# A change to a kernel

A Trainium2 kernel in Tile for eight cores. Each change is traced through the code before it is run; then its result is given, and at the end why.

## The kernel

This version passes the check below.

~~~python
import concourse.bass as bass
from concourse import mybir
from concourse.libnrt import PhysicalAddress, get_dma_mask_from_physical
from concourse.masks import make_identity
from concourse.replica_groups import logical_to_physical_core_id
BF = mybir.dt.bfloat16
F16 = mybir.dt.float16
F32 = mybir.dt.float32
U16 = mybir.dt.uint16
ALU = mybir.AluOpType
ACT = mybir.ActivationFunctionType
AX = mybir.AxisListType
WOFF = 130.0
AOFF = 1536.0
EPS = 1e-5
def input_shard_spec():
    ax = ("core_a", "core_b", "hbm")
    return {
        "x": (None, ax, None),
        "ctx_2048": (None, ax, None),
        "L0_xattn_ssm_kernel": (ax, None),
        "L0_xattn_D": (ax,),
    }
def kernel(tc, ins, outs):
    with tc.sbuf_pool(name="sb", bufs=1) as sb, \
            tc.psum_pool(name="psA", bufs=4) as psA, \
            tc.psum_pool(name="psT", bufs=2) as psT, \
            tc.psum_pool(name="psB", bufs=1) as psB:
        with tc.manual_schedule():
            y, every, col, cc = body(tc, ins, sb, psA, psT, psB)
        finish(tc, outs[0], y, every, col, cc)
def body(tc, ins, sb, psA, psT, psB):
    nc = tc.nc
    V, S, G, T = nc.vector, nc.scalar, nc.gpsimd, nc.tensor
    def st(shape, dt, name):
        return sb.tile(shape, dt, name=name)
    kp = st([1, 2, 384], BF, "kp")
    xr = st([128, 256], BF, "xr")
    kr = st([128, 256], BF, "kr")
    gg = st([128, 4], BF, "gg")
    M = st([128, 2, 256], BF, "M")
    wT = [st([128, 2, 1024], BF, "wgT"), st([128, 2, 1024], BF, "wuT"), st([128, 8, 256], BF, "wdT")]
    wnames = ["L0_ffn_w_gate", "L0_ffn_w_up", "L0_ffn_w_down"]
    ident = st([128, 128], BF, "ident")
    G.dma_start(out=xr[:], in_=ins["x"][:, :, :].rearrange("b m l -> m b l"))
    make_identity(nc, ident[:])
    G.dma_start(out=gg[:, 0:1], in_=ins["g_xattn"][:].partition_broadcast(128))
    def load_w(k, hf):
        nc.sync.dma_start_transpose(out=wT[k][:, :, hf * 512:(hf + 1) * 512],
                                    in_=ins[wnames[k]][hf * 512:(hf + 1) * 512, :])
    V.memset(kp[:, :, 0:128], 0.0)
    nc.sync.dma_start(out=kp[0:1, :, 128:384], in_=ins["L0_xattn_ssm_kernel"][:, :].unsqueeze(0))
    nc.sync.dma_start(out=kr[:], in_=ins["ctx_2048"][:, :, :].rearrange("b m l -> m b l"))
    nc.sync.dma_start(out=gg[:, 2:4], in_=ins["L0_xattn_D"][:].partition_broadcast(128))
    load_w(0, 0)
    load_w(0, 1)
    load_w(1, 0)
    load_w(1, 1)
    nc.sync.dma_start_transpose(out=wT[2][:], in_=ins[wnames[2]][:, :])
    identh = st([128, 128], F16, "identh")
    ones = st([128, 128], F32, "ones")
    cst = st([128, 5], F32, "cst")
    onec = st([128, 1], BF, "onec")
    negc = st([128, 1], BF, "negc")
    tg = st([128, 2], F32, "tg")
    wu_ = st([128, 1], F32, "wu_")
    dsc = st([128, 2], F32, "dsc")
    C = st([128, 2, 257], BF, "C")
    Dd = st([128, 2, 128], BF, "Dd")
    wsrc = st([128, 512], BF, "wsrc")
    V.memset(cst[:, 0:1], -0.5)
    V.memset(cst[:, 1:2], -WOFF)
    V.memset(cst[:, 2:3], -AOFF)
    V.memset(cst[:, 3:4], AOFF)
    V.memset(cst[:, 4:5], WOFF)
    S.activation(wu_[:], cst[:, 0:1], ACT.Sigmoid)
    kap = kp[:, :, :]
    for h in range(2):
        (S, G)[h].dma_start(out=M[:, h, :], in_=bass.AP(
            kap.tensor, kap.offset + 128 + 384 * h, [list(kap.ap[0]), [-1, 128], [1, 256]]))
    V.memset(wsrc[:], 0.0)
    V.memset(negc[:], -WOFF)
    V.memset(onec[:], 1.0)
    V.memset(ones[:], 1.0 / 262144.0)
    V.memset(C[:], -1.0 / 256.0)
    V.memset(C[:, :, 256:257], 1.0 / 256.0)
    misc = psB.tile([128, 512], F32, name="misc")
    def warm(n, cols=128):
        for _ in range(n):
            T.matmul(misc[:, 512 - cols:512], lhsT=wsrc[:, 0:128], rhs=wsrc[:, 0:cols], start=True, stop=True)
    warm(9, 256)
    s6 = st([128, V.BN_STATS_DIM], F32, "s6")
    mv1 = st([128, V.BN_AGGR_DIM], F32, "mv1")
    rs1 = st([128, 1], F32, "rs1")
    rt1 = st([128, 1], F32, "rt1")
    kT = st([128, 2, 128], BF, "kT")
    xTr = st([128, 2, 128], BF, "xTr")
    qT = st([128, 2, 128], BF, "qT")
    qn = st([128, 256], BF, "qn")
    kv = st([128, 2, 2, 8, 8, 8], BF, "kv")
    S.copy(dsc[:], gg[:, 2:4])
    for lb in range(2):
        V.tensor_tensor(out=C[:, lb, lb * 128:(lb + 1) * 128], in0=C[:, lb, lb * 128:(lb + 1) * 128], in1=ident[:], op=ALU.add)
    V.tensor_copy(identh[:], ident[:])
    V.bn_stats(s6[:], xr[:])
    kTp = psT.tile([128, 2, 128], BF, name="tp", tag="tp")
    for s in range(2):
        T.transpose(kTp[:, s, :], kr[:, s * 128:(s + 1) * 128], ident[:])
    xTp = psT.tile([128, 2, 128], BF, name="tp", tag="tp")
    for s in range(2):
        T.transpose(xTp[:, s, :], xr[:, s * 128:(s + 1) * 128], ident[:])
    V.bn_aggr(mv1[:], s6[:])
    for hh in range(2):
        V.tensor_scalar(out=Dd[:, hh, :], in0=ident[:], scalar1=dsc[:, hh:hh + 1], scalar2=None, op0=ALU.mult)
    S.copy(kT[:], kTp[:])
    S.copy(xTr[:], xTp[:])
    S.activation(tg[:, 0:1], gg[:, 0:1], ACT.Tanh)
    G.tensor_scalar(out=rs1[:], in0=mv1[:, 1:2], scalar1=1.0, scalar2=EPS, op0=ALU.mult, op1=ALU.add)
    G.tensor_tensor(out=rs1[:], in0=rs1[:], in1=cst[:, 0:1], op=ALU.pow)
    G.tensor_tensor(out=rt1[:], in0=rs1[:], in1=tg[:, 0:1], op=ALU.mult)
    warm(6)
    def mk_kv(E, s, h):
        a = kT[:, s, h * 64:(h + 1) * 64].rearrange("p (i b) -> p i b", i=8)
        E.tensor_tensor(
            out=kv[:, s, h], in0=a.unsqueeze(2).to_broadcast([128, 8, 8, 8]),
            in1=a.unsqueeze(1).to_broadcast([128, 8, 8, 8]), op=ALU.mult)
    x1 = psB.tile([128, 257], F32, name="x1")
    mk_kv(V, 0, 0)
    for s in range(2):
        T.matmul(x1[:], lhsT=xTr[:, s, :], rhs=C[:, s, :], start=(s == 0), stop=False)
    mk_kv(V, 0, 1)
    V.tensor_scalar(out=qn[:], in0=xr[:], scalar1=mv1[:, 0:1], scalar2=rt1[:], op0=ALU.subtract, op1=ALU.mult)
    mk_kv(V, 1, 0)
    mk_kv(G, 1, 1)
    G.dma_start(out=gg[:, 1:2], in_=ins["g_ffn"][:].partition_broadcast(128))
    every = st([128, 8, 256], BF, "every")
    P = st([128, 2, 8, 2, 64], BF, "P")
    Y = {}
    for lb, h in ((0, 0), (0, 1), (1, 0), (1, 1)):
        Y[lb, h] = psA.tile([128, 8, 8, 8], F32, name="Y", tag="Y")
    for h in range(2):
        T.matmul(Y[0, h][:], lhsT=Dd[:, h, :], rhs=kv[:, 0, h], start=True, stop=False)
    qTp = psT.tile([128, 2, 128], BF, name="tp", tag="tp")
    warm(2)
    for s in range(2):
        T.transpose(qTp[:, s, :], qn[:, s * 128:(s + 1) * 128], ident[:])
    for h in range(2):
        T.matmul(Y[0, h][:], lhsT=M[:, h, 0:128], rhs=kv[:, 0, h], start=False, stop=True)
    part = st([128, 6], F32, "part")
    junk = st([128, 2048], BF, "junk")
    junk2 = st([128, 256], BF, "junk2")
    wq = [st([128, 2, 1024], BF, "wgq"), st([128, 2, 1024], BF, "wuq"), st([128, 8, 256], BF, "wdq")]
    ws = [st([128, 1], F32, f"ws{k}") for k in range(3)]
    wi = [st([128, 1], F32, f"wi{k}") for k in range(3)]
    wv = [st([128, 2048], BF, f"wv{k}") for k in range(3)]
    wa = st([128, 1024], BF, "wa")
    wflat = [wT[k][:].rearrange("p a b -> p (a b)") for k in range(3)]
    qflat = [wq[k][:].rearrange("p a b -> p (a b)") for k in range(3)]
    def absum(k, hf):
        if k < 2:
            a = wT[k][:, :, hf * 512:(hf + 1) * 512]
        else:
            a = wT[k][:, hf * 4:(hf + 1) * 4, :]
        o = junk[:, hf * 1024:(hf + 1) * 1024].rearrange("p (a b) -> p a b", a=a.shape[1])
        S.activation(o, a, ACT.Abs, accum_out=part[:, 2 * k + hf:2 * k + hf + 1])
    def tot_mm(k):
        T.matmul(misc[:, 2 * k:2 * k + 2], lhsT=ones[:], rhs=part[:, 2 * k:2 * k + 2], start=True, stop=True)
    def tot_scale(k):
        V.tensor_scalar(out=ws[k][:], in0=misc[:, 2 * k:2 * k + 1], scalar1=misc[:, 2 * k + 1:2 * k + 2], scalar2=EPS,
                        op0=ALU.add, op1=ALU.add)
    def tot_recip(k):
        V.reciprocal(wi[k][:], ws[k][:])
    def round_(k, E=None, lo=0, hi=2048):
        (E or V).tensor_scalar(out=wv[k][:, lo:hi], in0=wflat[k][:, lo:hi], scalar1=wi[k][:], scalar2=WOFF, op0=ALU.mult, op1=ALU.add)
    def clip_(k, c=None, n=None):
        o, i = wq[k][:], wv[k][:].rearrange("p (a b) -> p a b", a=2)
        if c is not None:
            o, i = o[:, c, :], i[:, c, :]
        else:
            o, i = o[:, :, n * 512:(n + 1) * 512], i[:, :, n * 512:(n + 1) * 512]
        V.tensor_scalar(out=o, in0=i, scalar1=WOFF - 1, scalar2=WOFF + 1, op0=ALU.max, op1=ALU.min)
    def qmult(lb, h, i0=0, i1=8, src=None):
        q = qT[:, lb, h * 64:(h + 1) * 64].rearrange("p (i b) -> p i b", i=8)[:, i0:i1]
        V.tensor_tensor(out=P[:, lb, i0:i1, h, :].rearrange("p i (j b) -> p i j b", j=8),
                        in0=(src if src is not None else Y[lb, h])[:, i0:i1],
                        in1=q.unsqueeze(2).to_broadcast([128, i1 - i0, 8, 8]), op=ALU.mult)
    def x1_mm(lb, i0=0, i1=8, last=False):
        for i in range(i0, i1):
            T.matmul(x1[:], lhsT=P[:, lb, i].rearrange("p h x -> p (h x)"), rhs=C[:, lb, :],
                     start=False, stop=(last and i == i1 - 1))
    absum(0, 0)
    V.tensor_copy(qT[:], qTp[:])
    qmult(0, 0)
    for h in range(2):
        T.matmul(Y[1, h][:], lhsT=Dd[:, h, :], rhs=kv[:, 1, h], start=True, stop=False)
        T.matmul(Y[1, h][:], lhsT=M[:, h, 128:256], rhs=kv[:, 0, h], start=False, stop=False)
        T.matmul(Y[1, h][:], lhsT=M[:, h, 0:128], rhs=kv[:, 1, h], start=False, stop=True)
    absum(0, 1)
    qmult(0, 1)
    tot_mm(0)
    x1_mm(0)
    qmult(1, 0)
    absum(1, 0)
    tot_scale(0)
    qmult(1, 1, 0, 4)
    tot_recip(0)
    round_(0, G, 0, 1024)
    x1_mm(1, 0, 4)
    qmult(1, 1, 4, 8)
    round_(0, G, 1024, 2048)
    x1_mm(1, 4, 8, last=True)
    absum(1, 1)
    rs2 = st([128, 1], F32, "rs2")
    ssq = st([128, 1], F32, "ssq")
    mean = st([128, 1], F32, "mean")
    x1s = st([128, 256], F32, "x1s")
    am = st([128, 1], F32, "am")
    am2 = st([128, 1], F32, "am2")
    a2 = st([128, 1], F32, "a2")
    sx = st([128, 1], F32, "sx")
    xq = st([128, 256], F16, "xq")
    xT = st([128, 2, 128], BF, "xT")
    V.tensor_reduce(out=am[:], in_=x1[:, 0:256], axis=AX.X, op=ALU.max, apply_absolute_value=True)
    V.tensor_scalar(out=am2[:], in0=am[:], scalar1=EPS ** 1.5, scalar2=1.0 / 127.0, op0=ALU.max, op1=ALU.mult)
    V.reciprocal(a2[:], am2[:])
    S.activation(junk2[:], x1[:, 0:256], ACT.Square, accum_out=ssq[:])
    V.tensor_scalar(out=xq[:], in0=x1[:, 0:256], scalar1=a2[:], scalar2=AOFF, op0=ALU.mult, op1=ALU.add)
    clip_(0, c=0)
    warm(14)
    tot_mm(1)
    tot_scale(1)
    xqp = psT.tile([128, 2, 128], F16, name="tp", tag="tp")
    for s in range(2):
        T.transpose(xqp[:, s, :], xq[:, s * 128:(s + 1) * 128], identh[:])
    S.activation(xT[:], xqp[:], ACT.Identity, bias=cst[:, 2:3])
    warm(5)
    clip_(0, c=1)
    tot_recip(1)
    G.tensor_scalar(out=rs2[:], in0=ssq[:], scalar1=1.0 / 256.0, scalar2=EPS, op0=ALU.mult, op1=ALU.add)
    G.tensor_tensor(out=rs2[:], in0=rs2[:], in1=cst[:, 0:1], op=ALU.pow)
    round_(1)
    absum(2, 0)
    fg = st([128, 1], F32, "fg")
    fu = st([128, 1], F32, "fu")
    fi = st([128, 1], F32, "fi")
    cu = st([128, 1], F32, "cu")
    bg = st([128, 1], F32, "bg")
    G.tensor_tensor(out=sx[:], in0=am2[:], in1=rs2[:], op=ALU.mult)
    G.tensor_tensor(out=fg[:], in0=sx[:], in1=ws[0][:], op=ALU.mult)
    for c in range(2):
        T.matmul(misc[:, 8:9], lhsT=xT[:, c, :], rhs=negc[:], start=(c == 0), stop=(c == 1))
    S.activation(bg[:], misc[:, 8:9], ACT.Identity, scale=fg[:])
    S.copy(cu[:], misc[:, 8:9])
    G.tensor_tensor(out=fu[:], in0=sx[:], in1=ws[1][:], op=ALU.mult)
    h = st([128, 2, 512], F32, "h")
    sig = st([128, 2, 512], F32, "sig")
    gps, ups = [], []
    def ffn_mm(k, n, lst):
        p = psA.tile([128, 512], F32, name="Y", tag="Y")
        for c in range(2):
            T.matmul(p[:], lhsT=xT[:, c, :], rhs=wq[k][:, c, n * 512:(n + 1) * 512], start=(c == 0), stop=(c == 1))
        lst.append(p)
    ffn_mm(0, 0, gps)
    ffn_mm(0, 1, gps)
    S.activation(sig[:, 0, :], gps[0][:], ACT.Sigmoid, bias=bg[:], scale=fg[:])
    clip_(1, n=0)
    clip_(1, n=1)
    S.activation(sig[:, 1, :], gps[1][:], ACT.Sigmoid, bias=bg[:], scale=fg[:])
    ffn_mm(1, 0, ups)
    V.tensor_scalar(out=wa[:].bitcast(U16), in0=wflat[2][:, 1024:2048].bitcast(U16), scalar1=0x7FFF, scalar2=None, op0=ALU.bitwise_and)
    for k in range(8):
        T.matmul(misc[:, 6:7], lhsT=wa[:, k * 128:(k + 1) * 128], rhs=onec[:], start=(k == 0), stop=(k == 7))
    S.copy(part[:, 5:6], misc[:, 6:7])
    ffn_mm(1, 1, ups)
    tot_mm(2)
    hm = st([128, 2], F32, "hm")
    hA = st([128, 1], F32, "hA")
    hs = st([128, 1], F32, "hs")
    ah = st([128, 1], F32, "ah")
    fl = st([128, 1], F32, "fl")
    V.reciprocal(fi[:], fu[:])
    for n in range(2):
        V.scalar_tensor_tensor(out=h[:, n, :], in0=ups[n][:], scalar=cu[:], in1=sig[:, n, :], op0=ALU.add, op1=ALU.mult)
        V.tensor_reduce(out=hm[:, n:n + 1], in_=h[:, n, :], axis=AX.X, op=ALU.max, apply_absolute_value=True)
        if n == 0:
            tot_scale(2)
            V.tensor_scalar(out=fl[:], in0=fi[:], scalar1=EPS, scalar2=hm[:, 0:1], op0=ALU.mult, op1=ALU.max)
            tot_recip(2)
            V.tensor_scalar(out=hA[:], in0=fl[:], scalar1=1.0 / 127.0, scalar2=None, op0=ALU.mult)
            round_(2, G, 0, 1024)
            S.activation(wv[2][:, 1024:2048], wflat[2][:, 1024:2048], ACT.Identity, scale=wi[2][:], bias=cst[:, 4:5])
    S.activation(tg[:, 1:2], gg[:, 1:2], ACT.Tanh)
    S.copy(mean[:], x1[:, 256:257])
    S.activation(x1s[:], x1[:, 0:256], ACT.Identity, bias=mean[:])
    V.scalar_tensor_tensor(out=hs[:], in0=hm[:, 1:2], scalar=1.0 / 127.0, in1=hA[:], op0=ALU.mult, op1=ALU.max)
    V.reciprocal(ah[:], hs[:])
    for hf in range(2):
        S.activation(qflat[2][:, hf * 1024:(hf + 1) * 1024], wv[2][:, hf * 1024:(hf + 1) * 1024], ACT.Sign, bias=cst[:, 1:2])
    col = tc.collective(replica_groups=[list(range(8))], shared_outs=[every[:]], sems=1)
    cc = col.__enter__()
    c1 = st([128, 1], F32, "c1")
    c2 = st([128, 1], F32, "c2")
    c3 = st([128, 1], F32, "c3")
    G.tensor_tensor(out=c1[:], in0=fu[:], in1=ws[2][:], op=ALU.mult)
    G.tensor_tensor(out=c2[:], in0=c1[:], in1=tg[:, 1:2], op=ALU.mult)
    G.tensor_tensor(out=c3[:], in0=c2[:], in1=hs[:], op=ALU.mult)
    hq = st([128, 8, 128], F16, "hq")
    hT = st([128, 8, 128], BF, "hT")
    dn = psB.tile([128, 257], F32, name="x1")[:, 0:256]
    V.tensor_scalar(out=hq[:, 0:4, :].rearrange("p a b -> p (a b)"), in0=h[:, 0, :], scalar1=ah[:], scalar2=AOFF,
                    op0=ALU.mult, op1=ALU.add)
    V.tensor_scalar(out=hq[:, 4:8, :].rearrange("p a b -> p (a b)"), in0=h[:, 1, :], scalar1=ah[:], scalar2=AOFF,
                    op0=ALU.mult, op1=ALU.add)
    warm(30)
    for n in range(2):
        hp = psT.tile([128, 4, 128], F16, name="tp", tag="tp")
        for k in range(4):
            T.transpose(hp[:, k, :], hq[:, n * 4 + k, :], identh[:])
        V.tensor_scalar(out=hT[:, n * 4:(n + 1) * 4, :], in0=hp[:], scalar1=AOFF, scalar2=None, op0=ALU.subtract)
    for c in range(8):
        T.matmul(dn, lhsT=hT[:, c, :], rhs=wq[2][:, c, :], start=(c == 0), stop=(c == 7))
    y = st([128, 256], BF, "y")[:]
    V.scalar_tensor_tensor(out=y, in0=dn, scalar=c3[:], in1=x1s[:], op0=ALU.mult, op1=ALU.add)
    return y, every, col, cc
def finish(tc, out, y, every, col, cc):
    nc = tc.nc
    ov = out[:, :, :].rearrange("b (r m) l -> m b r l", r=8)
    (recv,) = cc.sems
    for arm in tc.SwitchCoreId([mybir.EngineType.Pool, mybir.EngineType.SP], n=128):
        me = arm.logical % 8
        cores = [PhysicalAddress.from_phys(logical_to_physical_core_id(arm.logical - me + r, 0), node_id=0)
                 for r in range(8)]
        masks = [get_dma_mask_from_physical(p.phys, cores[0].phys) for p in cores]
        cc.remote_dma(every[:, me, :], y, remote_sem=recv, pid=cores[0].pnc, routing_id=cores[0].rid,
                      dma_engine_mask=masks[me])
        if me == 0:
            cc.wait_inc(recv, sum(bin(m).count("1") for m in masks), acquire=[every[:]])
            nc.sync.dma_start(out=ov, in_=every[:])
    col.__exit__(None, None, None)
~~~

## The check

Each version is built for the chip and then run in the instruction-level simulator with its race detector on. The run must end, and the outputs must be finite and agree with the reference within bounds. A version can fail by a data race, a semaphore race, a deadlock, NaN or inf, wrong values, a read of memory that it has not written, or a refusal by the build. The simulator fills memory that was never written with NaN and refuses most reads of bytes that still belong to an earlier tile. Tile gives a tile its slot at its first write; tiles of one tag take their slots in the order in which the code first writes them, while other ready work may be reordered; a deadlock over slots is found when the kernel is built.

## Change 1, to the kernel above

~~~diff
--- before.py
+++ after.py
@@ -42,16 +42,16 @@
     wT = [st([128, 2, 1024], BF, "wgT"), st([128, 2, 1024], BF, "wuT"), st([128, 8, 256], BF, "wdT")]
     wnames = ["L0_ffn_w_gate", "L0_ffn_w_up", "L0_ffn_w_down"]
     ident = st([128, 128], BF, "ident")
-    G.dma_start(out=xr[:], in_=ins["x"][:, :, :].rearrange("b m l -> m b l"))
+    G.dma_start(out=kr[:], in_=ins["ctx_2048"][:, :, :].rearrange("b m l -> m b l"))
     make_identity(nc, ident[:])
-    G.dma_start(out=gg[:, 0:1], in_=ins["g_xattn"][:].partition_broadcast(128))
+    G.dma_start(out=gg[:, 2:4], in_=ins["L0_xattn_D"][:].partition_broadcast(128))
     def load_w(k, hf):
         nc.sync.dma_start_transpose(out=wT[k][:, :, hf * 512:(hf + 1) * 512],
                                     in_=ins[wnames[k]][hf * 512:(hf + 1) * 512, :])
     V.memset(kp[:, :, 0:128], 0.0)
+    nc.sync.dma_start(out=xr[:], in_=ins["x"][:, :, :].rearrange("b m l -> m b l"))
     nc.sync.dma_start(out=kp[0:1, :, 128:384], in_=ins["L0_xattn_ssm_kernel"][:, :].unsqueeze(0))
-    nc.sync.dma_start(out=kr[:], in_=ins["ctx_2048"][:, :, :].rearrange("b m l -> m b l"))
-    nc.sync.dma_start(out=gg[:, 2:4], in_=ins["L0_xattn_D"][:].partition_broadcast(128))
+    nc.sync.dma_start(out=gg[:, 0:1], in_=ins["g_xattn"][:].partition_broadcast(128))
     load_w(0, 0)
     load_w(0, 1)
     load_w(1, 0)
@@ -88,7 +88,7 @@
     def warm(n, cols=128):
         for _ in range(n):
             T.matmul(misc[:, 512 - cols:512], lhsT=wsrc[:, 0:128], rhs=wsrc[:, 0:cols], start=True, stop=True)
-    warm(9, 256)
+    warm(6, 256)
     s6 = st([128, V.BN_STATS_DIM], F32, "s6")
     mv1 = st([128, V.BN_AGGR_DIM], F32, "mv1")
     rs1 = st([128, 1], F32, "rs1")
@@ -98,27 +98,28 @@
     qT = st([128, 2, 128], BF, "qT")
     qn = st([128, 256], BF, "qn")
     kv = st([128, 2, 2, 8, 8, 8], BF, "kv")
-    S.copy(dsc[:], gg[:, 2:4])
     for lb in range(2):
         V.tensor_tensor(out=C[:, lb, lb * 128:(lb + 1) * 128], in0=C[:, lb, lb * 128:(lb + 1) * 128], in1=ident[:], op=ALU.add)
     V.tensor_copy(identh[:], ident[:])
     V.bn_stats(s6[:], xr[:])
+    xTp = psT.tile([128, 2, 128], BF, name="tp", tag="tp")
+    for s in range(2):
+        T.transpose(xTp[:, s, :], xr[:, s * 128:(s + 1) * 128], ident[:])
+    warm(2)
     kTp = psT.tile([128, 2, 128], BF, name="tp", tag="tp")
     for s in range(2):
         T.transpose(kTp[:, s, :], kr[:, s * 128:(s + 1) * 128], ident[:])
-    xTp = psT.tile([128, 2, 128], BF, name="tp", tag="tp")
-    for s in range(2):
-        T.transpose(xTp[:, s, :], xr[:, s * 128:(s + 1) * 128], ident[:])
     V.bn_aggr(mv1[:], s6[:])
+    V.tensor_copy(xTr[:], xTp[:])
+    S.copy(kT[:], kTp[:])
+    S.activation(tg[:, 0:1], gg[:, 0:1], ACT.Tanh)
+    S.copy(dsc[:], gg[:, 2:4])
     for hh in range(2):
-        V.tensor_scalar(out=Dd[:, hh, :], in0=ident[:], scalar1=dsc[:, hh:hh + 1], scalar2=None, op0=ALU.mult)
-    S.copy(kT[:], kTp[:])
-    S.copy(xTr[:], xTp[:])
-    S.activation(tg[:, 0:1], gg[:, 0:1], ACT.Tanh)
+        S.activation(Dd[:, hh, :], ident[:], ACT.Copy, scale=dsc[:, hh:hh + 1])
     G.tensor_scalar(out=rs1[:], in0=mv1[:, 1:2], scalar1=1.0, scalar2=EPS, op0=ALU.mult, op1=ALU.add)
     G.tensor_tensor(out=rs1[:], in0=rs1[:], in1=cst[:, 0:1], op=ALU.pow)
     G.tensor_tensor(out=rt1[:], in0=rs1[:], in1=tg[:, 0:1], op=ALU.mult)
-    warm(6)
+    warm(4)
     def mk_kv(E, s, h):
         a = kT[:, s, h * 64:(h + 1) * 64].rearrange("p (i b) -> p i b", i=8)
         E.tensor_tensor(
@@ -128,9 +129,8 @@
     mk_kv(V, 0, 0)
     for s in range(2):
         T.matmul(x1[:], lhsT=xTr[:, s, :], rhs=C[:, s, :], start=(s == 0), stop=False)
+    V.tensor_scalar(out=qn[:], in0=xr[:], scalar1=mv1[:, 0:1], scalar2=rt1[:], op0=ALU.subtract, op1=ALU.mult)
     mk_kv(V, 0, 1)
-    V.tensor_scalar(out=qn[:], in0=xr[:], scalar1=mv1[:, 0:1], scalar2=rt1[:], op0=ALU.subtract, op1=ALU.mult)
-    mk_kv(V, 1, 0)
     mk_kv(G, 1, 1)
     G.dma_start(out=gg[:, 1:2], in_=ins["g_ffn"][:].partition_broadcast(128))
     every = st([128, 8, 256], BF, "every")
@@ -138,14 +138,17 @@
     Y = {}
     for lb, h in ((0, 0), (0, 1), (1, 0), (1, 1)):
         Y[lb, h] = psA.tile([128, 8, 8, 8], F32, name="Y", tag="Y")
-    for h in range(2):
-        T.matmul(Y[0, h][:], lhsT=Dd[:, h, :], rhs=kv[:, 0, h], start=True, stop=False)
     qTp = psT.tile([128, 2, 128], BF, name="tp", tag="tp")
-    warm(2)
+    warm(6)
     for s in range(2):
         T.transpose(qTp[:, s, :], qn[:, s * 128:(s + 1) * 128], ident[:])
-    for h in range(2):
-        T.matmul(Y[0, h][:], lhsT=M[:, h, 0:128], rhs=kv[:, 0, h], start=False, stop=True)
+    def y_mm(lb, h):
+        T.matmul(Y[lb, h][:], lhsT=Dd[:, h, :], rhs=kv[:, lb, h], start=True, stop=False)
+        if lb:
+            T.matmul(Y[1, h][:], lhsT=M[:, h, 128:256], rhs=kv[:, 0, h], start=False, stop=False)
+        T.matmul(Y[lb, h][:], lhsT=M[:, h, 0:128], rhs=kv[:, lb, h], start=False, stop=True)
+    y_mm(0, 0)
+    y_mm(0, 1)
     part = st([128, 6], F32, "part")
     junk = st([128, 2048], BF, "junk")
     junk2 = st([128, 256], BF, "junk2")
@@ -172,13 +175,13 @@
         V.reciprocal(wi[k][:], ws[k][:])
     def round_(k, E=None, lo=0, hi=2048):
         (E or V).tensor_scalar(out=wv[k][:, lo:hi], in0=wflat[k][:, lo:hi], scalar1=wi[k][:], scalar2=WOFF, op0=ALU.mult, op1=ALU.add)
-    def clip_(k, c=None, n=None):
+    def clip_(k, E=None, c=None, n=None):
         o, i = wq[k][:], wv[k][:].rearrange("p (a b) -> p a b", a=2)
         if c is not None:
             o, i = o[:, c, :], i[:, c, :]
         else:
             o, i = o[:, :, n * 512:(n + 1) * 512], i[:, :, n * 512:(n + 1) * 512]
-        V.tensor_scalar(out=o, in0=i, scalar1=WOFF - 1, scalar2=WOFF + 1, op0=ALU.max, op1=ALU.min)
+        (E or V).tensor_scalar(out=o, in0=i, scalar1=WOFF - 1, scalar2=WOFF + 1, op0=ALU.max, op1=ALU.min)
     def qmult(lb, h, i0=0, i1=8, src=None):
         q = qT[:, lb, h * 64:(h + 1) * 64].rearrange("p (i b) -> p i b", i=8)[:, i0:i1]
         V.tensor_tensor(out=P[:, lb, i0:i1, h, :].rearrange("p i (j b) -> p i j b", j=8),
@@ -190,25 +193,27 @@
                      start=False, stop=(last and i == i1 - 1))
     absum(0, 0)
     V.tensor_copy(qT[:], qTp[:])
+    mk_kv(V, 1, 0)
+    y_mm(1, 0)
+    y_mm(1, 1)
     qmult(0, 0)
-    for h in range(2):
-        T.matmul(Y[1, h][:], lhsT=Dd[:, h, :], rhs=kv[:, 1, h], start=True, stop=False)
-        T.matmul(Y[1, h][:], lhsT=M[:, h, 128:256], rhs=kv[:, 0, h], start=False, stop=False)
-        T.matmul(Y[1, h][:], lhsT=M[:, h, 0:128], rhs=kv[:, 1, h], start=False, stop=True)
     absum(0, 1)
     qmult(0, 1)
     tot_mm(0)
     x1_mm(0)
-    qmult(1, 0)
+    qmult(1, 0, 0, 5)
     absum(1, 0)
     tot_scale(0)
-    qmult(1, 1, 0, 4)
+    qmult(1, 1, 0, 5)
     tot_recip(0)
     round_(0, G, 0, 1024)
-    x1_mm(1, 0, 4)
-    qmult(1, 1, 4, 8)
-    round_(0, G, 1024, 2048)
-    x1_mm(1, 4, 8, last=True)
+    x1_mm(1, 0, 5)
+    qmult(1, 0, 5, 8)
+    qmult(1, 1, 5, 8)
+    round_(0, V, 1024, 2048)
+    clip_(0, c=1)
+    clip_(0, G, c=0)
+    x1_mm(1, 5, 8, last=True)
     absum(1, 1)
     rs2 = st([128, 1], F32, "rs2")
     ssq = st([128, 1], F32, "ssq")
@@ -224,22 +229,24 @@
     V.tensor_scalar(out=am2[:], in0=am[:], scalar1=EPS ** 1.5, scalar2=1.0 / 127.0, op0=ALU.max, op1=ALU.mult)
     V.reciprocal(a2[:], am2[:])
     S.activation(junk2[:], x1[:, 0:256], ACT.Square, accum_out=ssq[:])
+    absum(2, 0)
     V.tensor_scalar(out=xq[:], in0=x1[:, 0:256], scalar1=a2[:], scalar2=AOFF, op0=ALU.mult, op1=ALU.add)
-    clip_(0, c=0)
-    warm(14)
     tot_mm(1)
     tot_scale(1)
+    V.tensor_scalar(out=wa[:].bitcast(U16), in0=wflat[2][:, 1024:2048].bitcast(U16), scalar1=0x7FFF, scalar2=None, op0=ALU.bitwise_and)
+    warm(16)
     xqp = psT.tile([128, 2, 128], F16, name="tp", tag="tp")
     for s in range(2):
         T.transpose(xqp[:, s, :], xq[:, s * 128:(s + 1) * 128], identh[:])
-    S.activation(xT[:], xqp[:], ACT.Identity, bias=cst[:, 2:3])
-    warm(5)
-    clip_(0, c=1)
+    for k in range(8):
+        T.matmul(misc[:, 6:7], lhsT=wa[:, k * 128:(k + 1) * 128], rhs=onec[:], start=(k == 0), stop=(k == 7))
     tot_recip(1)
+    V.tensor_scalar(out=xT[:], in0=xqp[:], scalar1=AOFF, scalar2=None, op0=ALU.subtract)
+    warm(2)
+    S.copy(part[:, 5:6], misc[:, 6:7])
     G.tensor_scalar(out=rs2[:], in0=ssq[:], scalar1=1.0 / 256.0, scalar2=EPS, op0=ALU.mult, op1=ALU.add)
     G.tensor_tensor(out=rs2[:], in0=rs2[:], in1=cst[:, 0:1], op=ALU.pow)
     round_(1)
-    absum(2, 0)
     fg = st([128, 1], F32, "fg")
     fu = st([128, 1], F32, "fu")
     fi = st([128, 1], F32, "fi")
@@ -267,32 +274,26 @@
     clip_(1, n=1)
     S.activation(sig[:, 1, :], gps[1][:], ACT.Sigmoid, bias=bg[:], scale=fg[:])
     ffn_mm(1, 0, ups)
-    V.tensor_scalar(out=wa[:].bitcast(U16), in0=wflat[2][:, 1024:2048].bitcast(U16), scalar1=0x7FFF, scalar2=None, op0=ALU.bitwise_and)
-    for k in range(8):
-        T.matmul(misc[:, 6:7], lhsT=wa[:, k * 128:(k + 1) * 128], rhs=onec[:], start=(k == 0), stop=(k == 7))
-    S.copy(part[:, 5:6], misc[:, 6:7])
+    tot_mm(2)
     ffn_mm(1, 1, ups)
-    tot_mm(2)
+    S.activation(tg[:, 1:2], gg[:, 1:2], ACT.Tanh)
+    S.copy(mean[:], x1[:, 256:257])
+    S.activation(x1s[:], x1[:, 0:256], ACT.Identity, bias=mean[:])
     hm = st([128, 2], F32, "hm")
-    hA = st([128, 1], F32, "hA")
     hs = st([128, 1], F32, "hs")
     ah = st([128, 1], F32, "ah")
     fl = st([128, 1], F32, "fl")
     V.reciprocal(fi[:], fu[:])
+    G.tensor_scalar(out=fl[:], in0=fi[:], scalar1=EPS, scalar2=1.0, op0=ALU.mult, op1=ALU.mult)
     for n in range(2):
         V.scalar_tensor_tensor(out=h[:, n, :], in0=ups[n][:], scalar=cu[:], in1=sig[:, n, :], op0=ALU.add, op1=ALU.mult)
-        V.tensor_reduce(out=hm[:, n:n + 1], in_=h[:, n, :], axis=AX.X, op=ALU.max, apply_absolute_value=True)
         if n == 0:
             tot_scale(2)
-            V.tensor_scalar(out=fl[:], in0=fi[:], scalar1=EPS, scalar2=hm[:, 0:1], op0=ALU.mult, op1=ALU.max)
-            tot_recip(2)
-            V.tensor_scalar(out=hA[:], in0=fl[:], scalar1=1.0 / 127.0, scalar2=None, op0=ALU.mult)
-            round_(2, G, 0, 1024)
-            S.activation(wv[2][:, 1024:2048], wflat[2][:, 1024:2048], ACT.Identity, scale=wi[2][:], bias=cst[:, 4:5])
-    S.activation(tg[:, 1:2], gg[:, 1:2], ACT.Tanh)
-    S.copy(mean[:], x1[:, 256:257])
-    S.activation(x1s[:], x1[:, 0:256], ACT.Identity, bias=mean[:])
-    V.scalar_tensor_tensor(out=hs[:], in0=hm[:, 1:2], scalar=1.0 / 127.0, in1=hA[:], op0=ALU.mult, op1=ALU.max)
+    tot_recip(2)
+    round_(2, G, 0, 1024)
+    S.activation(wv[2][:, 1024:2048], wflat[2][:, 1024:2048], ACT.Identity, scale=wi[2][:], bias=cst[:, 4:5])
+    V.tensor_reduce(out=hm[:, 0:1], in_=h[:].rearrange("p a b -> p (a b)"), axis=AX.X, op=ALU.max, apply_absolute_value=True)
+    V.tensor_scalar(out=hs[:], in0=hm[:, 0:1], scalar1=fl[:], scalar2=1.0 / 127.0, op0=ALU.max, op1=ALU.mult)
     V.reciprocal(ah[:], hs[:])
     for hf in range(2):
         S.activation(qflat[2][:, hf * 1024:(hf + 1) * 1024], wv[2][:, hf * 1024:(hf + 1) * 1024], ACT.Sign, bias=cst[:, 1:2])
~~~

### Trace

1. The hunks, in order.
 - Loads: `kr` and `gg[:, 2:4]` move to the Pool queue; `xr` and `gg[:, 0:1]` move to SP.
 - Warm counts change: `misc` columns 256:512 or 384:512.
 - `xTp` is transposed before `kTp` (tag `tp`, 2 slots); `xTr` is copied by Vector; `S.copy(dsc)` moves; `Dd` is made by a ScalarE Copy with `scale=dsc`.
 - `qn` comes before `mk_kv(V, 0, 1)`; `mk_kv(V, 1, 0)` moves after `qT`.
 - `y_mm` replaces the Y matmul loops (tag `Y`, 4 slots).
 - `clip_` gains `E`; the block-0 clips move up, and c=0 runs on Pool.
 - `qmult` and `x1_mm` split at 5 instead of 4; `round_(0)` upper half moves to Vector.
 - `absum(2, 0)`, the `wa` mask and the `misc[:, 6:7]` group move up; `xT` is made by Vector.
 - `tot_mm(2)`, `tg[:, 1:2]`, `mean` and `x1s` move up; `hA` goes; `fl` is on Pool; one reduce covers all of `h`.

2. Loads. Does SP now cast? The Trainium skill's DMA page says a casting DMA needs the Pool queue. The destinations `xr` and `gg` are BF. The printed lines do not declare the dtype of `x` or `g_xattn`. SP already carried `ctx_2048`, `L0_xattn_D` and the SSM kernel into BF tiles, and `dma_start_transpose` took the weights, which that page limits to 2-byte elements. The output also leaves on SP from the BF tile `every`. These show bf16 storage for the neighbours; `x` and `g_xattn` are likely the same but not proved. The access shape for `xr` is the one `kr` used on SP. A small residue stays here.

3. Readers of the loads. `V.bn_stats(s6[:], xr[:])` and the transposes of `xr` and `kr` read the tiles under unchanged names, after the loads in code order. `S.copy(dsc[:], gg[:, 2:4])` still follows its DMA, and `ACT.Tanh` on `gg[:, 0:1]` follows its own. Four columns are split 0, 1 and 2:4, so no byte of `gg` has two writers.

4. Slots of `tp`. First writes run `xTp`, `kTp`, `qTp`, `xqp`, `hp`, `hp`. Slot 0 holds `xTp`, last read by `V.tensor_copy(xTr[:], xTp[:])`, which precedes `qTp`. Slot 1 holds `kTp`, last read by `S.copy(kT[:], kTp[:])`. `qTp` takes one of the two slots and is read by `V.tensor_copy(qT[:], qTp[:])`; `xqp` takes the other and is read by the new `V.tensor_scalar(out=xT[:]...)`. Both `hp` tiles come after these. Could the late `mk_kv(V, 1, 0)` block PE? PE issues the `qTp` transposes, then `y_mm(0, 0)` and `y_mm(0, 1)`, before `y_mm(1, 0)`. Vector needs only the `qTp` transposes to reach `mk_kv(V, 1, 0)`. No cycle.

5. `Dd` on ScalarE. `dsc` is F32 [128, 2], and its slice is a [128, 1] scale. The Trainium skill's ScalarE page gives scale as an immediate or a per-partition pointer, with fp32 inside; Copy without a bias pointer fits. The value is `ident * dsc` rounded to BF, as before. `S.copy(dsc)` stands directly before it on the same engine, and Tile's dependency adds the wait.

6. `y_mm`. For (0, h): Dd with start, then `M[:, h, 0:128]` with stop. For (1, h): Dd with start, `M[:, h, 128:256]` with `kv[:, 0, h]`, then `M[:, h, 0:128]` with `kv[:, 1, h]` and stop. These are the same terms as before, each Y tile in its own bank. `kv[:, 1, 0]` is written by `mk_kv(V, 1, 0)` just before `y_mm(1, 0)`, and `kv[:, 1, 1]` by Pool earlier.

7. Are all P elements written before `x1_mm` reads them? Trip i=0: `qmult(1, 0, 0, 5)` and `qmult(1, 1, 0, 5)` wrote both h. Trip i=4: the same two. Trips i=5 to 7: `qmult(1, 0, 5, 8)` and `qmult(1, 1, 5, 8)` precede `x1_mm(1, 5, 8, last=True)`. Stop falls on i=7. The `x1` bank holds one group, opened once at s=0. Closed.

8. Weight 0. `round_(0, G, 0, 1024)` writes `wv` 0:1024, which is c=0; `clip_(0, G, c=0)` reads it. `round_(0, V, 1024, 2048)` feeds `clip_(0, c=1)`. `wi[0]` comes from `tot_recip(0)` before both. Max and min on BF in SBUF need no PSUM from Pool. The later calls `clip_(1, n=0)` and `clip_(1, n=1)` use keywords, so the inserted `E` takes no wrong argument. All of `wq[0]` is written before `ffn_mm(0, 0)`.

9. `misc` order on PE: `tot_mm(1)` to columns 2:4, warm to 384:512, eight matmuls to 6:7, warm, 8:9, `tot_mm(2)` to 4:6. Does a warm start break the open 6:7 group? The eight run without another `misc` write between them on PE. The PSUM page states that a first matmul clears bits, not data, so the finished column 6 survives `warm(2)` until `S.copy(part[:, 5:6], misc[:, 6:7])`. Column 8 likewise survives for `bg` and `cu`. Reads by Vector or ScalarE beside PE writes are serialised by Tile's per-bank tracking.

10. `part` for k=2. `absum(2, 0)` writes column 4, the copy writes column 5, and `tot_mm(2)` reads 4:6 after both. `wa` masks `wflat[2]` 1024:2048, while `absum(2, 0)` covers `wT[2][:, 0:4, :]`, flat 0:1024. Halves disjoint and complete; the load of `wT[2]` is tracked.

11. `xT`. `subtract` of AOFF from the F16 PSUM tile equals adding -AOFF, and the Vector write goes to SBUF. One PSUM tensor input, so legal; `hT` has the same form.

12. The tail. The old scale was max(hm1/127, max(fi*EPS, hm0)/127). The new one is max(hm, fl)/127 with hm over all 1024 columns and `fl` = fi*EPS*1.0: equal up to rounding. `fi` is written by Vector before Pool reads it. `hm[:, 1:2]` has no reader left, and `hA` none. `tot_scale(2)` precedes `tot_recip(2)`, which precedes both halves of the `wv[2]` rounding.

13. `x1` reuse. `mean` and `x1s` read `x1` after its last matmul, and ahead of `dn`, which takes the same single slot. The `Y` slots for `gps` and `ups` follow the last `qmult`. PSUM still uses 4 + 2 + 2 banks.

14. Weighing. No fault was met. The riskiest new access is the `xr` load on SP, whose source dtype is not printed; the SP load of `ctx_2048` into a BF tile and the BF store on SP speak for bf16. The tightest dependency is `y_mm(1, 0)` on the late `kv[:, 1, 0]`, closed by `mk_kv(V, 1, 0)` directly above it. The forecast is a pass.

Verdict before the run: it passes the check (chance of passing: 85 in 100).

### Result

The version passed the check.

## Why change 1 passed

A near version read memory that it had not written, or went out of bounds:

~~~text
concourse.bass_interp.WorkerFailure: Worker process crashed during simulation: 1 (exit code 1), 2 (exit code 1), 3 (exit code 1), 4 (exit code 1), 5 (exit code 1), 6 (exit code 1), 7 (exit code 1), 8 (exit code 1)
Worker 1 raised RuntimeError: Attempt to read data for sbuf tensor kv_172 (id: 34) accessed memory that's uninitialized
(The other workers' errors are in this exception's `raised`, and on stderr.)
~~~

From that version to this one:

~~~diff
--- before.py
+++ after.py
@@ -150,6 +150,4 @@
     y_mm(0, 0)
     y_mm(0, 1)
-    y_mm(1, 0)
-    y_mm(1, 1)
     part = st([128, 6], F32, "part")
     junk = st([128, 2048], BF, "junk")
@@ -197,4 +195,6 @@
     V.tensor_copy(qT[:], qTp[:])
     mk_kv(V, 1, 0)
+    y_mm(1, 0)
+    y_mm(1, 1)
     qmult(0, 0)
     absum(0, 1)
@@ -232,7 +232,7 @@
     absum(2, 0)
     V.tensor_scalar(out=xq[:], in0=x1[:, 0:256], scalar1=a2[:], scalar2=AOFF, op0=ALU.mult, op1=ALU.add)
+    tot_mm(1)
     tot_scale(1)
     V.tensor_scalar(out=wa[:].bitcast(U16), in0=wflat[2][:, 1024:2048].bitcast(U16), scalar1=0x7FFF, scalar2=None, op0=ALU.bitwise_and)
-    tot_mm(1)
     warm(16)
     xqp = psT.tile([128, 2, 128], F16, name="tp", tag="tp")
~~~

The weak place is the late `kv[:, 1, 0]`. The change moves `mk_kv(V, 1, 0)` behind `V.tensor_copy(qT[:], qTp[:])`, so every matmul that reads `kv[:, 1, 0]` must be written after it. `y_mm(1, 0)` reads that block twice, through `Dd` and through `M[:, h, 0:128]`. Here it stands directly below `mk_kv(V, 1, 0)`, so Tile sees a write followed by a read and adds the wait.

In the near version `y_mm(1, 0)` and `y_mm(1, 1)` stood right after `y_mm(0, 1)`, above the write. Tile takes dependencies in code order, so the matmul had no earlier writer to wait for, and the simulator stopped with "Attempt to read data for sbuf tensor kv_172 ... accessed memory that's uninitialized". The message names the tensor, not the block; by the code the block is `kv[:, 1, 0]`, since the other three blocks are written above that point.

The near version also put `tot_scale(1)` before `tot_mm(1)`, so as written it would read `misc[:, 2:4]` before the totals were formed. Its message does not mention `misc`. In this version `tot_mm(1)` comes first. The rule comes from the code, the message and the documented tracking of accesses as they are traced.

On a chip. No chip run of this version is shown, and a pass in the simulator leaves that open.

The trace in hindsight. The forecast was right. Steps 6 and 14 decided it: the write by `mk_kv(V, 1, 0)` stands above `y_mm(1, 0)`. Step 9 listed `tot_mm(1)` to columns 2:4 but did not set it against `tot_scale(1)`, the other order the near version broke. Step 2 rested on source dtypes that are not printed; the pass settles that the build takes the SP loads of `x` and `g_xattn`. Recounted: steps 7 and 8 hold, with the split at 5 covering 0 to 4 and 5 to 7 for both heads, and both halves of `wv[0]` rounded before their clips. Step 12's scale also recounts as equal up to rounding.

To carry over. When a change delays a producer such as `mk_kv(V, 1, 0)` and regroups its consumers in a helper, check in code order that every call of the helper stands below the write of each block it reads.
